# A change to a kernel

A Trainium2 kernel in raw Bass. Each change is traced through the code before it is run; then its result is given, and at the end why.

## The inputs

The reference program's inputs, by name, type and shape:

~~~text
L0_attn_x: float32 [1, 2048, 128]
L0_attn_Wq: float32 [128, 1024]
L0_attn_Wk: float32 [128, 1024]
L0_attn_Wv: float32 [128, 1024]
L0_attn_Wo: float32 [1024, 128]
L0_attn_W_feat: float32 [64, 128]
L0_ffn_Wr1: float32 [128, 32]
L0_ffn_br1: float32 [32]
L0_ffn_Wr2: float32 [32, 8]
L0_ffn_br2: float32 [8]
L0_ffn_Ws1: float32 [128, 512]
L0_ffn_bs1: float32 [512]
L0_ffn_Ws2: float32 [512, 128]
L0_ffn_bs2: float32 [128]
L0_ffn_We1: float32 [8, 128, 512]
L0_ffn_be1: float32 [8, 512]
L0_ffn_We2: float32 [8, 512, 128]
L0_ffn_be2: float32 [8, 128]
~~~

## The kernel

This version passes the check below. Parts that the changes do not touch are left out, as marked.

~~~python
from contextlib import ExitStack
import concourse.bass as bass
import concourse.mybir as mybir
F32 = mybir.dt.float32
F32R = mybir.dt.float32r
U32 = mybir.dt.uint32
I32 = mybir.dt.int32
ALU = mybir.AluOpType
ACT = mybir.ActivationFunctionType
AX = mybir.AxisListType
P = 128
HD = 64
NF = 128
HG = 4
NCHUNK = 16
UNIT = 4
TU = UNIT * P
# ... lines 18 to 20 left out
def build(nc, x, Wq, Wk, Wv, Wo, W_feat, Wr1, br1, Wr2, br2, Ws1, bs1, Ws2, bs2, We1, be1, We2, be2, out):
    T, C = x.shape[1], x.shape[2]
    H = Wq.shape[1] // HD
    NG = H // HG
# ... lines 25 to 27 left out
    E, _, I = We1.shape
    IB = I // P
    TOP = 2
    TILES = TOP * NCHUNK + E - 1
    SHIFT = P.bit_length() - 1
    RING = 3
# ... lines 34 to 36 left out
    x_slots = nc.dram_tensor("x_slots", (TILES * P, C), F32, kind="Internal").ap()
    y_slots = nc.dram_tensor("y_slots", (TILES * P, C), F32, kind="Internal").ap()
    with ExitStack() as ctx:
        def sb(name, shape, dt=F32):
            return ctx.enter_context(nc.sbuf_tensor(name, shape, dt))
        def sem(name):
            return ctx.enter_context(nc.semaphore(name))
        x_sb = sb("x_sb", [P, NCHUNK, C])
        xn = sb("xn", [P, NCHUNK, C])
        xT_hi = sb("xT_hi", [P, T], F32R)
        xT_lo = sb("xT_lo", [P, T], F32R)
# ... lines 48 to 52 left out
        minus_mean = sb("minus_mean", [P, NCHUNK])
        w_raw = sb("w_raw", [P, 3, GW])
# ... lines 55 to 64 stand in the diff
        hid = area[:, 0:2 * I * UNIT].rearrange("p (s b t) -> p s b t", s=2, b=IB)
        v1 = sb("v1", [P, 2, UNIT, HG, EV])
        causal = sb("causal", [P, P])
        den = sb("den", [P, HG])
# ... lines 69 to 72 left out
        small = sb("small", [P, used])
        probs = small[:, places["probs"]].rearrange("p (h q) -> p h q", h=HG)
        k_tok = small[:, places["k_tok"]].rearrange("p (h f) -> p h f", h=HG)
        state = small[:, places["state"]].rearrange("p (s h e) -> p s h e", s=2, h=HG)
        y = small[:, places["y"]].rearrange("p (h d) -> p h d", h=HG)
        yT = small[:, places["yT"]].rearrange("p (b t) -> p b t", b=2)
# ... lines 79 to 85 stand in the diff
        br1_c = sb("br1_c", [R, 1])
        wr2 = sb("wr2", [R + 1, E])
        gate = sb("gate", [P, NCHUNK, E])
# ... lines 89 to 92 left out
        top_e = sb("top_e", [P, NCHUNK, 2])
        tp = sb("tp", [P, 2, NCHUNK])
# ... lines 95 to 101 stand in the diff
        upto = sb("upto", [P, NCHUNK, E])
        count_i = sb("count_i", [P, E], I32)
        tiles_of = sb("tiles_of", [P, E])
        tile_end = sb("tile_end", [P, E])
        slot_base = sb("slot_base", [P, E])
        slot_f = sb("slot_f", [P, TOP, NCHUNK])
        slot = sb("slot", [P, TOP, NCHUNK], U32)
        iota_t = sb("iota_t", [P, TILES, E - 1])
        expert_f = sb("expert_f", [P, TILES])
        expert = sb("expert", [P, TILES], I32)
        wtokT = sb("wtokT", [P, P])
        be2_bd = sb("be2_bd", [P, NCHUNK, C])
        bs2_b = sb("bs2_b", [P, C])
# ... lines 115 to 123 stand in the diff
        got = e1_raw[:, :, :].rearrange("p a (b k c) -> p (a b) k c", b=2, k=TOP)
        bank = [ctx.enter_context(nc.psum_tensor(f"bank{i}", [P, 512], F32)) for i in range(8)]
        PROJ, VY, FEAT, SCORE, KTOK, OUT, STATE = bank[0], bank[1], bank[2:4], bank[4], bank[5], bank[6], bank[7]
# ... lines 127 to 133 stand in the diff
        bd_zero = sem("bd_zero")
        half_done = sem("half_done")
        var_done, eps_done, pow_done, rstd_done = sem("var_done"), sem("eps_done"), sem("pow_done"), sem("rstd_done")
        r_split = sem("r_split")
        w_hi_done = [sem("wq_hi_done"), sem("wk_hi_done"), sem("wv_hi_done")]
        w_split = [sem("wq_split"), sem("wk_split"), sem("wv_split")]
        hi_done = sem("hi_done")
        e1_split = sem("e1_split")
        xn_done, xn_half_done = sem("xn_done"), sem("xn_half_done")
        xt_ready, xhi_done, xlo_done = sem("xt_ready"), sem("xhi_done"), sem("xlo_done")
        dve = sem("dve")
# ... lines 145 to 151 stand in the diff
        outp_ready, y_done = sem("outp_ready"), sem("y_done")
        vy_ready, v_done, yt_ready, yt_done = sem("vy_ready"), sem("v_done"), sem("yt_ready"), sem("yt_done")
        den_done, lgs_done = sem("den_done"), sem("lgs_done")
        st_ready, st_done, s_added = sem("st_ready"), sem("st_done"), sem("s_added")
        chosen_done, rank_ready, rank_done, slots_done = sem("chosen_done"), sem("rank_ready"), sem("rank_done"), sem("slots_done")
        experts_done, scattered, zeroed = sem("experts_done"), sem("scattered"), sem("zeroed")
        xg_in = [sem(f"xg_in{i}") for i in range(RING)]
        h_ready, h_done = sem("h_ready"), sem("h_done")
        o_ready, o_done = sem("o_ready"), sem("o_done")
        t_placed, t_ready, t_hi, t_lo = sem("t_placed"), sem("t_ready"), sem("t_hi"), sem("t_lo")
        l1_ready, l1_biased, l1_done = sem("l1_ready"), sem("l1_biased"), sem("l1_done")
        ht_ready, ht_done = sem("ht_ready"), sem("ht_done")
        l2_ready, l2_done = sem("l2_ready"), sem("l2_done")
        stored, gathered, combined = sem("stored"), [sem(f"gathered{i}") for i in range(4)], sem("combined")
        g_done, m_done, res_done = sem("g_done"), sem("m_done"), sem("res_done")
        block = ctx.enter_context(nc.Block())
        FEAT_AHEAD, PROJ_AHEAD = 4, 5
        def group_0(step, after, between):
            for i in range(-PROJ_AHEAD, NCHUNK):
                step(0, i, NCHUNK)
                between(i)
            after(0)
        def other_groups(eng, step, after, between, first_chunk):
            end = NG * NCHUNK
            for i in range(-PROJ_AHEAD, 0):
                step(1, i, end)
            first_chunk()
            with eng.Fori(1, NG - 1) as g:
                for i in range(NCHUNK):
                    step(g, i, end)
                after(g)
            for i in range(NCHUNK):
                step(NG - 1, i, end)
                between(i)
            after(NG - 1)
        def proj_bank(i):
            return SCORE if i < 0 and (i + PROJ_AHEAD) % 2 else PROJ
        def ahead(g, i, by, end):
            return i + by >= 0 and not (isinstance(g, int) and g * NCHUNK + i + by >= end)
# ... lines 191 to 193 left out
        def over_tiles(eng, turn):
# ... lines 195 to 197 left out
            with eng.Fori(0, last // RING) as r:
                for k in range(RING):
                    turn(r * RING + k, k)
            for s in range(last, TILES):
                turn(s, s % RING)
# ... lines 203 to 209 stand in the diff
            for u in range(NU):
                sp.dma_start(x_sb[:, u * UNIT:(u + 1) * UNIT, :], x_d[:, u * UNIT:(u + 1) * UNIT, :]).then_inc(x_in[u], 16)
            for j, (src, arrived) in enumerate(((Wq, w_in[0]), (Wk, w_in[1]), (Wv, w_in[2]))):
                sp.dma_start(w_raw[:, j, :], src[:, 0:GW]).then_inc(arrived, 16)
            sp.wait_ge(bd_zero, 1)
            sp.dma_start(wr1[:, 0:R], Wr1).then_inc(r_in, 16)
# ... lines 216 to 246 stand in the diff
                             x_slots[m * per * P:(m + 1) * per * P, :].rearrange("(n p) c -> p n c", p=P)).then_inc(xg_in[m], 16)
            with sp.Fori(1, NG - 1) as g:
                for j, src in enumerate((Wq, Wk, Wv)):
                    sp.wait_ge(w_split[j], g + 1)
                    sp.dma_start(w_raw[:, j, :], src[:, bass.ds((g + 1) * GW, GW)]).then_inc(w_in[j], 16)
            for u in range(NU):
                sp.wait_ge(res_done, u + 1)
                sp.dma_start(out_d[:, u * UNIT:(u + 1) * UNIT, :], x_sb[:, u * UNIT:(u + 1) * UNIT, :]).then_inc(out_done, 16)
            sp.wait_ge(out_done, 16 * NU)
        @block.gpsimd
        def _(pool):
            nc.gpsimd.memset(ident[:, :], 0.0).then_inc(consts_done, 1)
            pool.wait_ge(consts_done, 1)
# ... lines 260 to 274 left out
            for u in range(NU):
                part = slice(u * UNIT, (u + 1) * UNIT)
                pool.wait_ge(var_done, u + 1)
                nc.gpsimd.tensor_scalar(rstd[:, part], mean_var[:, part, 1], LN_EPS, None, ALU.add).then_inc(eps_done, 1)
                pool.wait_ge(eps_done, u + 1)
                nc.gpsimd.tensor_tensor(rstd[:, part], rstd[:, part], minus_half[:, part], ALU.pow).then_inc(pow_done, 1)
            nc.gpsimd.affine_select(out=before[:, :], in_=before[:, :], compare_op=ALU.is_gt, fill=0.0, base=0,
                                    pattern=[[1, P]], channel_multiplier=-1).then_inc(consts_done, 1)
            splits = [0]
            def split(hi, lo, raw):
                nc.gpsimd.tensor_copy(hi, raw).then_inc(hi_done, 1)
                splits[0] += 1
                pool.wait_ge(hi_done, splits[0])
                return nc.gpsimd.tensor_tensor(lo, raw, hi.bitcast(F32), ALU.subtract)
# ... lines 289 to 317 stand in the diff
                nc.tensor.matmul(dst, l_hi, r_hi, start=start, stop=False)
                nc.tensor.matmul(dst, l_hi, r_lo, start=False, stop=False)
                return nc.tensor.matmul(dst, l_lo, r_hi, start=False, stop=stop)
            pe.wait_ge(consts_done, 2)
# ... lines 322 to 328 left out
            def step(g, i, end):
# ... lines 330 to 332 left out
                if attends:
# ... lines 334 to 339 left out
                    if i < NCHUNK - 1:
                        for h in range(HG):
                            last = nc.tensor.transpose(KTOK[:, h * P:(h + 1) * P],
                                                       phi[:, u, 1, h, c * P:(c + 1) * P], ident[:, :])
                        last.then_inc(ktok_ready, 1)
                def feature(h):
# ... lines 346 to 356 stand in the diff
                    if b == 0 and t0 == 0:
# ... lines 358 to 367 stand in the diff
                def values():
                    j = (i + FEAT_AHEAD) % NCHUNK
                    if j == 0:
                        pe.wait_ge(w_split[2], g + (i + FEAT_AHEAD) // NCHUNK + 1)
                    if i > -FEAT_AHEAD:
                        pe.wait_ge(v_done, n + FEAT_AHEAD)
# ... lines 374 to 376 left out
                if i < 0:
                    if g == 0 and i == -PROJ_AHEAD:
                        pe.wait_ge(xlo_done, 1)
                    if g == 0 and i == -PROJ_AHEAD + 1:
                        pe.wait_ge(xlo_done, NU)
# ... lines 382 to 398 stand in the diff
                        pe.wait_ge(v_done, n + UNIT)
                    for h in range(HG):
# ... lines 401 to 428 left out
            def after(g):
                output(g, NCHUNK - 1, OUT)
            def between(i):
                u = i + PROJ_AHEAD
                if u < NU:
                    if u == 0:
                        pe.wait_ge(r_split, 1)
                    if u == NU - 1:
                        pe.wait_ge(rh_done, 1)
                    pe.wait_ge(xlo_done, u + 1)
                    mm3(router_bank[u][:, :], wr1_hi, wr1_lo, xT_hi[:, u * TU:(u + 1) * TU],
                        xT_lo[:, u * TU:(u + 1) * TU]).then_inc(rh_ready, 1)
                if u == NU:
                    pe.wait_ge(half_done, 1)
                    pe.wait_ge(rh_done, NU)
                    for n in range(NCHUNK):
                        last = nc.tensor.matmul(STATE[:, n * E:(n + 1) * E],
                                                hr[:, n * P:(n + 1) * P], wr2[:, :], start=True, stop=True)
                    last.then_inc(lg_ready, 1)
                    pe.wait_ge(lg_done, 1)
                if i == 9:
                    pe.wait_ge(chosen_done, 1)
                    nc.tensor.matmul(KTOK[:, 0:P], before[:, :], wtmp[:, :, :], start=True, stop=True)
                    nc.tensor.matmul(KTOK[:, P:2 * P], ones[:, :], wtmp[:, :, :], start=True,
                                     stop=True).then_inc(rank_ready, 1)
                    pe.wait_ge(rank_done, 1)
            pe.wait_ge(wo_in, 16)
# ... lines 456 to 466 stand in the diff
                for b in range(IB):
                    if u > 0:
# ... lines 469 to 475 stand in the diff
                    shared_first(u + 1)
                pe.wait_ge(h_done, (u + 1) * IB)
                if u >= 2:
                    pe.wait_ge(o_done, u - 1)
                dst = bank[4 + u % 2]
                nc.tensor.matmul(dst[:, :], wtokT[:, :], be2_bd[:, u * UNIT:(u + 1) * UNIT, :], start=True,
                                 stop=False, skip_group_check=True)
                for c in range(UNIT):
                    for b in range(IB):
                        last = nc.tensor.matmul(dst[:, c * P:(c + 1) * P], hid[:, u % 2, b, c * P:(c + 1) * P],
# ... lines 486 to 491 stand in the diff
                return pe.snap(experts[k], min_val=0, max_val=E - 1)
            def turn(s, k):
# ... lines 494 to 498 left out
                if within(s, X_AHEAD):
# ... lines 500 to 502 left out
                    nc.tensor.transpose(bank[3][:, 0:P], x_ring[:, k, :], ident[:, :]).then_inc(t_ready, 1)
                if within(s, L1_AHEAD):
                    kk = (k + L1_AHEAD) % RING
# ... lines 506 to 513 stand in the diff
                    pe.reg_load(experts[k], expert[0:1, bass.ds(s + X_AHEAD, 1)])
                if within(s, 0):
                    pe.wait_ge(ht_done, s + 1)
# ... lines 517 to 521 left out
            pe.wait_ge(l1_done, TILES)
            other_groups(pe, step, after, nothing, lambda: pe.wait_ge(l2_done, TILES))
        @block.scalar
        def _(act):
# ... lines 526 to 549 left out
            def step(g, i, end):
                n = g * NCHUNK + i
                if i in RESPLIT and not isinstance(g, int):
                    j, slots = RESPLIT[i]
                    act.wait_ge(w_in[j], g * 16 + 32)
                    act.wait_ge(vy_ready if j == 2 else proj_ready, g * NCHUNK + slots)
                    nc.scalar.copy(w_hi[:, j, :], w_raw[:, j, :]).then_inc(w_hi_done[j], 1)
                if 0 <= i < NCHUNK - 1:
                    act.wait_ge(ktok_ready, g * (NCHUNK - 1) + (i + 1))
                    nc.scalar.copy(k_tok[:, :, :], KTOK[:, :]).then_inc(ktok_done, 1)
                def features(h):
                    b, u = i % UNIT, (i + FEAT_AHEAD) // UNIT % 2
                    act.wait_ge(feat_ready, n * 2 + (2 * FEAT_AHEAD + h + 1))
                    nc.scalar.activation(phi[:, u, b // 2, b % 2 * 2 + h, :], FEAT[h][:, :], ACT.Exp).then_inc(phi_done, 1)
                def values():
                    act.wait_ge(vy_ready, n + FEAT_AHEAD + 1)
                    if i >= 0:
                        act.wait_ge(yt_ready, n + 1)
                    if i == -FEAT_AHEAD:
# ... lines 569 to 587 stand in the diff
                if i >= 0:
                    act.wait_ge(yt_ready, n + 1)
                    nc.scalar.copy(yT[:, :, :], VY[:, GW:2 * GW]).then_inc(yt_done, 1)
            def after(g):
                pass
            def between(i):
                u = i + PROJ_AHEAD
                if u < NU:
                    act.wait_ge(rh_ready, u + 1)
                    nc.scalar.activation(hr[0:R, u * TU:(u + 1) * TU], router_bank[u][0:R, :], ACT.Relu,
                                         bias=br1_c[:, :]).then_inc(rh_done, 1)
                if i == 2:
                    act.wait_ge(lgs_done, 1)
                    nc.scalar.activation(gate[:, :, :], gate[:, :, :], ACT.Exp).then_inc(ex_done, 1)
                if i == 5:
                    act.wait_ge(d_done, 1)
                    nc.scalar.activation(row2[:, :], row2[:, :], ACT.Exp, scale=0.5).then_inc(e2x_done, 1)
# ... lines 605 to 619 left out
            def turn(s, k):
# ... lines 621 to 626 left out
                if within(s, L1_AHEAD):
                    kk = (k + L1_AHEAD) % RING
                    act.wait_ge(l1_biased, s + (L1_AHEAD + 1))
                    nc.scalar.activation(h_tile[:, kk, :], h_tile[:, kk, :], ACT.Silu).then_inc(l1_done, 1)
            over_tiles(act, turn)
            def gate_steps(i):
                if i == GATE_STEP:
                    act.wait_ge(combined, NCHUNK)
                    nc.scalar.activation(acc[:, :, :], acc[:, :, :], ACT.Silu).then_inc(g_done, 1)
            other_groups(act, step, after, gate_steps, lambda: None)
        @block.vector
        def _(vec):
            chain = [0]
            def link(ins):
# ... lines 641 to 648 stand in the diff
                for n in range(u * UNIT, (u + 1) * UNIT):
                    last = nc.vector.bn_stats(stats[:, n, :], x_sb[:, n, :])
                link(last)
# ... lines 652 to 654 left out
            def scale(u):
                part = slice(u * UNIT, (u + 1) * UNIT)
                vec.wait_ge(pow_done, u + 1)
                nc.vector.scalar_tensor_tensor(minus_mean[:, part], mean_var[:, part, 0], -1.0, rstd[:, part],
                                               ALU.mult, ALU.mult).then_inc(rstd_done, 1)
# ... lines 660 to 663 left out
            def low_part(u):
                vec.wait_ge(xhi_done, u + 1)
                t = slice(u * TU, (u + 1) * TU)
                nc.vector.tensor_tensor(xT_lo[:, t], bank[u][:, :], xT_hi[:, t].bitcast(F32),
                                        ALU.subtract).then_inc(xlo_done, 1)
# ... lines 669 to 677 left out
            vec.wait_ge(w_hi_done[0], 1)
            nc.vector.tensor_tensor(w_lo[:, 0, :], w_raw[:, 0, :], w_hi[:, 0, :].bitcast(F32),
# ... lines 680 to 685 stand in the diff
                                        ALU.subtract).then_inc(w_split[j], 1)
            def step(g, i, end):
                n = g * NCHUNK + i
                if i in RESPLIT and not isinstance(g, int):
                    j = RESPLIT[i][0]
                    vec.wait_ge(w_hi_done[j], g + 2)
                    nc.vector.tensor_tensor(w_lo[:, j, :], w_raw[:, j, :], w_hi[:, j, :].bitcast(F32),
                                            ALU.subtract).then_inc(w_split[j], 1)
                if i >= 0:
                    vec.wait_ge(score_ready, n + 1)
                    nc.vector.tensor_tensor(probs[:, :, :], SCORE[:, :].rearrange("p (h q) -> p h q", q=P),
# ... lines 697 to 705 stand in the diff
                    nc.vector.tensor_scalar(den[:, :], o[:, :, HD], NF * EPS, None, ALU.add).then_inc(den_done, 1)
                    vec.wait_ge(den_done, n * 2 + 1)
                    nc.vector.reciprocal(den[:, :], den[:, :]).then_inc(den_done, 1)
                    vec.wait_ge(den_done, n * 2 + 2)
                    nc.vector.tensor_tensor(y[:, :, :], o[:, :, 0:HD], den[:, :].unsqueeze(2).to_broadcast([P, HG, HD]),
                                            ALU.mult).then_inc(y_done, 1)
                    vec.wait_ge(st_ready, g * (NCHUNK + 1) + (i + 1))
                    if i > 0:
                        gather(i - 1, STATE)
                    if i < NCHUNK - 1:
                        new, old = state[:, (i + 1) % 2, :, :], state[:, i % 2, :, :]
                        delta = STATE[:, 0:HG * EV].rearrange("p (h e) -> p h e", e=EV)
                        if i == 0:
                            nc.vector.tensor_copy(new, delta).then_inc(st_done, 1)
                        else:
                            vec.wait_ge(st_done, g * (NCHUNK - 1) + i)
                            nc.vector.tensor_tensor(new, delta, old, ALU.add).then_inc(st_done, 1)
            def gather(i, src):
                nc.vector.tensor_tensor(s_sum[:, i, :], src[:, 384:384 + C], s_sum[:, i, :], ALU.add).then_inc(s_added, 1)
            def after(g):
                vec.wait_ge(st_ready, g * (NCHUNK + 1) + (NCHUNK + 1))
                gather(NCHUNK - 1, OUT)
# ... lines 728 to 733 stand in the diff
                if i == 1:
                    vec.wait_ge(lg_done, 1)
                    link(nc.vector.tensor_reduce(row1[:, :], gate[:, :, :], AX.X, ALU.max))
                    nc.vector.tensor_tensor(gate[:, :, :], gate[:, :, :], bc(row1[:, :]), ALU.subtract).then_inc(lgs_done, 1)
                if i == 3:
                    vec.wait_ge(ex_done, 1)
# ... lines 740 to 760 left out
                if i == 9:
# ... lines 762 to 781 left out
                    nc.vector.tensor_copy(slot[:, :, :], slot_f[:, :, :]).then_inc(slots_done, 1)
                if i == 10:
                    link(nc.vector.tensor_tensor(iota_t[:, :, :], iota_t[:, :, :],
                                                 tile_end[:, 0:E - 1].unsqueeze(1).to_broadcast([P, TILES, E - 1]), ALU.is_ge))
                    link(nc.vector.tensor_reduce(expert_f[:, :], iota_t[:, :, :], AX.X, ALU.add))
                    nc.vector.tensor_copy(expert[:, :], expert_f[:, :]).then_inc(experts_done, 1)
                    for k in range(TOP):
# ... lines 789 to 801 stand in the diff
                nc.vector.tensor_tensor(acc[:, u * UNIT:(u + 1) * UNIT, :],
# ... lines 803 to 808 stand in the diff
                if within(s, L1_AHEAD):
                    kk = (k + L1_AHEAD) % RING
                    of = nc.vector.value_load(expert[0:1, bass.ds(s + L1_AHEAD, 1)], min_val=0, max_val=E - 1)
                    vec.wait_ge(l1_ready, s + (L1_AHEAD + 1))
                    nc.vector.tensor_tensor(h_tile[:, kk, :], bank[kk][:, :], e1_b[:, bass.ds(of, 1), :], ALU.add).then_inc(l1_biased, 1)
                if within(s, X_AHEAD):
                    vec.wait_ge(t_hi, s + (X_AHEAD + 1))
                    nc.vector.tensor_tensor(xg_lo[:, k, :], bank[3][:, 0:P], xg_hi[:, k, :].bitcast(F32),
                                            ALU.subtract).then_inc(t_lo, 1)
                if within(s, PLACE_AHEAD):
                    nc.vector.tensor_copy(x_ring[:, (k + PLACE_AHEAD) % RING, :],
                                          x_tiles[:, bass.ds(s + PLACE_AHEAD, 1), :]).then_inc(t_placed, 1)
                if within(s, 0):
                    vec.wait_ge(l2_ready, s + 1)
                    nc.vector.tensor_copy(y_tiles[:, bass.ds(s, 1), :], bank[5 + k][:, 0:C]).then_inc(l2_done, 1)
            over_tiles(vec, turn)
            def finish(u):
                part = slice(u * UNIT, (u + 1) * UNIT)
                nc.vector.tensor_tensor(s_sum[:, part, :], s_sum[:, part, :], acc[:, part, :], ALU.mult).then_inc(m_done, 1)
# ... lines 828 to 844 stand in the diff
NAMES = ['L0_attn_x', 'L0_attn_Wq', 'L0_attn_Wk', 'L0_attn_Wv', 'L0_attn_Wo', 'L0_attn_W_feat',
         'L0_ffn_Wr1', 'L0_ffn_br1', 'L0_ffn_Wr2', 'L0_ffn_br2', 'L0_ffn_Ws1', 'L0_ffn_bs1', 'L0_ffn_Ws2',
# ... lines 847 to 861 left out
~~~

## The check

Each version is built for the chip and then run in the instruction-level simulator with its race detector on. The run must end, and the outputs must be finite and agree with the reference within bounds. A version can fail by a data race, a semaphore race, a deadlock, NaN or inf, wrong values, a read of memory that it has not written, or a refusal by the build. The simulator fills memory that was never written with NaN and refuses most reads of bytes that still belong to an earlier tile. The race detector takes semaphore waits and drains, with what follows from them, as order. Queue order serves between TensorE's matmuls and transposes, except in the row-tile case below; on another engine it does not order a compute instruction's write after an earlier compute instruction's read, whatever the distance. It also counts as data races, when nothing orders them, two engines on one PSUM bank and 32-partition quadrant, reads included; two matmuls from different row tiles of one tiling mode into one bank and quadrant; and two Pool instructions in which different Q7 cores both read or both write the same 16 partitions, the cores being counted from each operand's start partition. A wait on an engine's compute instruction covers its earlier compute instructions. Most reads of SBUF or PSUM bytes last written under another tensor's name are refused, padding included.

## Change 1, to the kernel above

~~~diff
--- before.py
+++ after.py
@@ -55,10 +55,10 @@
         w_hi = sb("w_hi", [P, 3, GW], F32R)
         w_lo = sb("w_lo", [P, 3, GW], F32R)
         wo = sb("wo", [P, H * HD // P, C])
-        wf_q = sb("wf_q", [P, 2, NF])
-        area = sb("area", [P, 5 * HG * TU])
+        wf_hi = sb("wf_hi", [P, 2, NF], F32R)
+        wf_lo = sb("wf_lo", [P, 2, NF], F32R)
+        area = sb("area", [P, max(4 * HG * TU, 2 * TILES * C)])
         phi = area[:, 0:4 * HG * TU].rearrange("p (u a h t) -> p u a h t", u=2, a=2, h=HG)
-        stack = area[:, 4 * HG * TU:].rearrange("p (s h t) -> p s h t", s=2, h=2)
         hr = area[0:R + 1, 2 * HG * TU:2 * HG * TU + T]
         y_tiles = area[:, 0:TILES * C].rearrange("p (n c) -> p n c", c=C)
         x_tiles = area[:, TILES * C:2 * TILES * C].rearrange("p (n c) -> p n c", c=C)
@@ -79,7 +79,8 @@
         h_tile = small[:, 0:RING * I].rearrange("p (s i) -> p s i", s=RING)
         hT_tile = small[:, RING * I:(RING + 1) * I].rearrange("p (b t) -> p b t", b=IB)
         s_sum = sb("s_sum", [P, NCHUNK, C])
-        wr1 = sb("wr1", [P, P])
+        wr1 = small[:, 0:P]
+        wf_raw = small[:, P:P + 2 * NF].rearrange("p (h f) -> p h f", h=2)
         xg_hi = sb("xg_hi", [P, RING, P], F32R)
         xg_lo = sb("xg_lo", [P, RING, P], F32R)
         wr1_hi, wr1_lo = xg_hi[:, 0, :], xg_lo[:, 0, :]
@@ -95,7 +96,7 @@
         iota_e = sb("iota_e", [P, NCHUNK, E])
         wtok = sb("wtok", [P, NCHUNK, E])
         chosen = sb("chosen", [P, TOP, NCHUNK, E])
-        wtmp = sb("wtmp", [P, NCHUNK, E])
+        wtmp = gate
         before = sb("before", [P, P])
         ones = sb("ones", [P, P])
         ranks = sb("ranks", [P, 2, NCHUNK, E])
@@ -115,9 +116,13 @@
         e1_raw = sb("e1_raw", [P, 2, I])
         e1_hi = sb("e1_hi", [P, E + 1, I], F32R)
         e1_lo = sb("e1_lo", [P, E + 1, I], F32R)
+        EARLY = E + 1 - 4 * TU // I
+        stack_hi = e1_hi[:, EARLY:, :].rearrange("p e i -> p (e i)").rearrange("p (s h t) -> p s h t", s=2, h=2)
+        stack_lo = e1_lo[:, EARLY:, :].rearrange("p e i -> p (e i)").rearrange("p (s h t) -> p s h t", s=2, h=2)
         s1_rows = sb("s1_rows", [P, P])
         s1_b = sb("s1_b", [P, IB])
         e1_b = sb("e1_b", [P, E, I])
+        squares = e1_b[:, 0:2, :]
         e2 = sb("e2", [P, E + 1, IB, C])
         acc = xn
         x_ring = e1_raw[:, 0, 0:RING * C].rearrange("p (s c) -> p s c", c=C)
@@ -127,7 +132,7 @@
         x_in = [sem(f"x_in{i}") for i in range(NU)]
         w_in = [sem("wq_in"), sem("wk_in"), sem("wv_in")]
         wo_in, wf_in = sem("wo_in"), sem("wf_in")
-        r_in, b_in, e2_in, bd_in = sem("r_in"), sem("b_in"), sem("e2_in"), sem("bd_in")
+        r_in, b_in, e2_in, bd_in, e1b_in = sem("r_in"), sem("b_in"), sem("e2_in"), sem("bd_in"), sem("e1b_in")
         e1_in = [sem("e1_in0"), sem("e1_in1")]
         out_done = sem("out_done")
         consts_done = sem("consts_done")
@@ -145,7 +150,9 @@
         rh_ready, rh_done, lg_ready = sem("rh_ready"), sem("rh_done"), sem("lg_ready")
         lg_done, ex_done, d_done, e2x_done = sem("lg_done"), sem("ex_done"), sem("d_done"), sem("e2x_done")
         w_done, wt_ready, wt_done = sem("w_done"), sem("wt_ready"), sem("wt_done")
-        proj_ready, q_copied, q_squared = sem("proj_ready"), sem("q_copied"), sem("q_squared")
+        wf_high, wf_split = sem("wf_high"), sem("wf_split")
+        proj_ready = sem("proj_ready")
+        q_high, q_low, squared, sq_high, sq_half_low, sq_low = sem("q_high"), sem("q_low"), sem("squared"), sem("sq_high"), sem("sq_half_low"), sem("sq_low")
         feat_ready, phi_done = sem("feat_ready"), sem("phi_done")
         score_ready, masked = sem("score_ready"), sem("masked")
         ktok_ready, ktok_done = sem("ktok_ready"), sem("ktok_done")
@@ -203,7 +210,8 @@
         def within(s, by):
             return not isinstance(s, int) or 0 <= s + by < TILES
         RESPLIT = {9: (0, 14), 11: (1, 16), 12: (2, 16)}
-        GATE_STEP = 12
+        GATHERS = {i: (i // 3 * 4 + 2, i // 3 * 4 + 3) if i % 3 == 2 else (i // 3 * 4 + i % 3,) for i in range(NCHUNK // 4 * 3)}
+        GATE_STEP = 13
         ZERO_DMAS = -(-TILES // NCHUNK)
         @block.sync
         def _(sp):
@@ -216,31 +224,37 @@
             sp.dma_start(br1_c[:, :], br1.rearrange("(r a) -> r a", a=1)).then_inc(r_in, 16)
             sp.dma_start(wr2[0:R, :], Wr2).then_inc(r_in, 16)
             sp.dma_start(wr2[R:R + 1, :], br2.rearrange("(a e) -> a e", a=1)).then_inc(r_in, 16)
-            sp.dma_start(wf_q[0:HD, 0, :], W_feat).then_inc(wf_in, 16)
-            sp.dma_start(wf_q[HD:P, 1, :], W_feat).then_inc(wf_in, 16)
+            sp.dma_start(wf_raw[0:HD, 0, :], W_feat).then_inc(wf_in, 16)
+            sp.dma_start(wf_raw[HD:P, 1, :], W_feat).then_inc(wf_in, 16)
             sp.dma_start(wo[:, :, :], Wo.rearrange("(b p) c -> p b c", p=P)).then_inc(wo_in, 16)
             for j, src in enumerate((Wq, Wk, Wv)):
                 sp.wait_ge(w_split[j], 1)
                 sp.dma_start(w_raw[:, j, :], src[:, GW:2 * GW]).then_inc(w_in[j], 16)
+            def first_layer(e):
+                if e >= 2:
+                    sp.wait_ge(e1_split, e - 1)
+                sp.dma_start(e1_raw[:, e % 2, :], Ws1 if e == 0 else We1[e - 1]).then_inc(e1_in[e % 2], 16)
+            first_layer(0)
+            first_layer(1)
             sp.wait_ge(bd_zero, 2)
             slots_by_row = x_slots.rearrange("(p n) c -> p n c", p=P)
             for n in range(0, TILES, NCHUNK):
                 w = min(NCHUNK, TILES - n)
                 sp.dma_start(slots_by_row[:, n:n + w, :], be2_bd[:, 0:w, :]).then_inc(zeroed, 16)
-            for e in range(E + 1):
-                if e >= 2:
-                    sp.wait_ge(e1_split, e - 1)
-                sp.dma_start(e1_raw[:, e % 2, :], Ws1 if e == E else We1[e]).then_inc(e1_in[e % 2], 16)
             sp.dma_start(s1_rows[0:IB, :], bs1.rearrange("(b p) -> b p", p=P)).then_inc(b_in, 16)
             sp.dma_start(bs2_b[:, :], bs2.rearrange("(a c) -> a c", a=1).broadcast_to([P, C])).then_inc(b_in, 16)
-            sp.dma_start(e1_b[:, :, :], be1.rearrange("(a e) i -> a e i", a=1).broadcast_to([P, E, I])).then_inc(b_in, 16)
             sp.dma_start(e2[:, 0:E, :, :], We2.rearrange("e (b p) c -> p e b c", p=P)).then_inc(e2_in, 16)
             sp.dma_start(e2[:, E, :, :], Ws2.rearrange("(b p) c -> p b c", p=P)).then_inc(e2_in, 16)
+            for e in range(2, EARLY + 2):
+                first_layer(e)
             sp.wait_ge(zeroed, 16 * ZERO_DMAS)
             for n in range(NCHUNK):
                 sp.dma_start(be2_bd[n * E:(n + 1) * E, n, :], be2).then_inc(bd_in, 16)
+            for e in range(EARLY + 2, E + 1):
+                first_layer(e)
             sp.wait_ge(scattered, 16 * TOP * NCHUNK)
             sp.wait_ge(s_added, NCHUNK)
+            sp.dma_start(e1_b[:, :, :], be1.rearrange("(a e) i -> a e i", a=1).broadcast_to([P, E, I])).then_inc(e1b_in, 16)
             per = TILES // RING
             for m in range(RING):
                 sp.dma_start(x_tiles[:, m * per:(m + 1) * per, :],
@@ -289,29 +303,74 @@
             pool.wait_ge(r_in, 64)
             split(wr1_hi, wr1_lo, wr1[:, :]).then_inc(r_split, 1)
             nc.gpsimd.memset(v1[:, :, :, :, :], 1.0).then_inc(consts_done, 1)
-            nc.gpsimd.memset(s_sum[:, :, :], 0.0).then_inc(consts_done, 1)
-            nc.gpsimd.memset(be2_bd[:, :, :], 0.0).then_inc(bd_zero, 1)
-            for e in range(E + 1):
+            pool.wait_ge(r_split, 1)
+            pool.wait_ge(consts_done, 5)
+            def step(g, i, end):
+                if ahead(g, i, PROJ_AHEAD, end):
+                    s = (i + PROJ_AHEAD) % 2
+                    slot_end = g * NCHUNK + (i + PROJ_AHEAD + 1)
+                    def low(rows, h):
+                        return nc.gpsimd.tensor_tensor(stack_lo[rows, s, h, :], squares[rows, s, :],
+                                                       stack_hi[rows, s, h, :].bitcast(F32), ALU.subtract)
+                    if not isinstance(slot_end, int) or slot_end > 1:
+                        pool.wait_ge(sq_low, slot_end - 1)
+                    pool.wait_ge(sq_high, slot_end)
+                    low(slice(HD, P), 0).then_inc(sq_half_low, 1)
+                    pool.wait_ge(sq_half_low, slot_end)
+                    low(slice(0, HD), 1).then_inc(sq_low, 1)
+            def scatter(k, n):
+                nc.gpsimd.indirect_dma_start(x_slots, bass.IndirectOffsetOnAxis(ap=slot[:, k, n:n + 1], axis=0),
+                                             xn[:, n, :], None).then_inc(scattered, 16)
+            SCATTER_STEP, PER_STEP = 10, 2
+            def first_layer(e):
                 pool.wait_ge(e1_in[e % 2], 16 * (e // 2 + 1))
                 split(e1_hi[:, e, :], e1_lo[:, e, :], e1_raw[:, e % 2, :]).then_inc(e1_split, 1)
-            pool.wait_ge(slots_done, 1)
-            pool.wait_ge(zeroed, 16 * ZERO_DMAS)
-            for n in range(NCHUNK):
-                for k in range(TOP):
-                    nc.gpsimd.indirect_dma_start(x_slots, bass.IndirectOffsetOnAxis(ap=slot[:, k, n:n + 1], axis=0),
-                                                 xn[:, n, :], None).then_inc(scattered, 16)
+            def between(i):
+                if -1 <= i < EARLY + 1:
+                    pool.wait_ge(sq_low, i + PROJ_AHEAD + 1)
+                if i == -1:
+                    nc.gpsimd.memset(s_sum[:, :, :], 0.0).then_inc(consts_done, 1)
+                    pool.wait_ge(consts_done, 6)
+                if i == 0:
+                    nc.gpsimd.memset(be2_bd[:, :, :], 0.0).then_inc(bd_zero, 1)
+                    pool.wait_ge(bd_zero, 2)
+                if 1 <= i < EARLY + 1:
+                    first_layer(i - 1)
+                    pool.wait_ge(e1_split, i)
+                if i >= SCATTER_STEP:
+                    if i == SCATTER_STEP:
+                        pool.wait_ge(slots_done, 1)
+                        pool.wait_ge(zeroed, 16 * ZERO_DMAS)
+                    first = (i - SCATTER_STEP) * PER_STEP
+                    for n in range(first, min(first + PER_STEP, NCHUNK)):
+                        for k in range(TOP):
+                            scatter(k, n)
+            def after(g):
+                pass
+            group_0(step, after, between)
+            pool.wait_ge(s_added, NCHUNK)
+            pool.wait_ge(sq_low, NCHUNK)
+            for e in range(EARLY, E + 1):
+                first_layer(e)
+                for n in range((NCHUNK - SCATTER_STEP) * PER_STEP, NCHUNK):
+                    if (n - EARLY) % (E + 1 - EARLY) == e - EARLY:
+                        for k in range(TOP):
+                            scatter(k, n)
             by_tile = y_slots.rearrange("(n p) c -> p n c", p=P)
             with pool.Fori(0, TILES // RING) as r:
                 pool.wait_ge(l2_done, r * RING + RING)
                 at = bass.ds(r * RING, RING)
                 nc.gpsimd.dma_start(by_tile[:, at, :], y_tiles[:, at, :]).then_inc(stored, 16)
-            pool.wait_ge(stored, 16 * (TILES // RING))
-            for n in range(NCHUNK):
-                if n >= 4:
-                    pool.wait_ge(combined, n - 3)
-                for k in range(TOP):
-                    nc.gpsimd.indirect_dma_start(got[:, n % 4, k, :], None, y_slots,
-                                                 bass.IndirectOffsetOnAxis(ap=slot[:, k, n:n + 1], axis=0)).then_inc(gathered[n % 4], 16)
+            def gather_chunks(i):
+                for n in GATHERS.get(i, ()):
+                    if n == 0:
+                        pool.wait_ge(stored, 16 * (TILES // RING))
+                    if n >= 4:
+                        pool.wait_ge(combined, n - 3)
+                    for k in range(TOP):
+                        nc.gpsimd.indirect_dma_start(got[:, n % 4, k, :], None, y_slots,
+                                                     bass.IndirectOffsetOnAxis(ap=slot[:, k, n:n + 1], axis=0)).then_inc(gathered[n % 4], 16)
+            other_groups(pool, step, after, gather_chunks, lambda: None)
         @block.tensor
         def _(pe):
             def mm3(dst, l_hi, l_lo, r_hi, r_lo, start=True, stop=True):
@@ -346,11 +405,12 @@
                     j = n + FEAT_AHEAD
                     s = (i + FEAT_AHEAD) % 2
                     if h == 0:
-                        pe.wait_ge(q_squared, j + 1)
+                        pe.wait_ge(q_low, j + 1)
+                        pe.wait_ge(sq_low, j + 1)
                     if not isinstance(j, int) or j > 0:
                         pe.wait_ge(phi_done, j * 2 + (h - 1))
-                    nc.tensor.matmul(FEAT[h][:, :], wf_q[:, h, :], stack[:, s, h, :],
-                                     start=True, stop=True).then_inc(feat_ready, 1)
+                    mm3(FEAT[h][:, :], wf_hi[:, h, :], wf_lo[:, h, :], stack_hi[:, s, h, :],
+                        stack_lo[:, s, h, :]).then_inc(feat_ready, 1)
                 def project():
                     b = (i + PROJ_AHEAD) % UNIT
                     t0 = (i + PROJ_AHEAD) % NCHUNK // UNIT * TU
@@ -358,10 +418,9 @@
                         pe.wait_ge(w_split[0], g + (i + PROJ_AHEAD) // NCHUNK + 1)
                     if b == 2 and t0 == 0:
                         pe.wait_ge(w_split[1], g + (i + PROJ_AHEAD) // NCHUNK + 1)
-                    if i >= 0:
-                        pe.wait_ge(q_copied, n + PROJ_AHEAD)
-                    elif i >= 2 - PROJ_AHEAD:
-                        pe.wait_ge(q_copied, n + PROJ_AHEAD - 1)
+                    if i >= 2 - PROJ_AHEAD:
+                        left = n + (PROJ_AHEAD if i >= 0 else PROJ_AHEAD - 1)
+                        pe.wait_ge(q_low, left)
                     cols = slice(b % 2 * P, b % 2 * P + P)
                     mm3(proj_bank(i)[:, :], w_hi[:, b // 2, cols], w_lo[:, b // 2, cols], xT_hi[:, t0:t0 + TU],
                         xT_lo[:, t0:t0 + TU]).then_inc(proj_ready, 1)
@@ -382,17 +441,17 @@
                     project()
                     if ahead(g, i, FEAT_AHEAD, end):
                         values()
+                elif ahead(g, i, PROJ_AHEAD, end):
+                    project()
                 if ahead(g, i, FEAT_AHEAD, end):
                     if i == -FEAT_AHEAD:
-                        pe.wait_ge(wf_in, 32)
+                        pe.wait_ge(wf_split, 1)
                     feature(0)
                 if attends and i > 0:
                     pe.wait_ge(st_done, g * (NCHUNK - 1) + i)
                     for h in range(HG):
                         nc.tensor.matmul(OUT[:, h * EV:(h + 1) * EV], phi[:, u, 0, h, c * P:(c + 1) * P],
                                          state[:, i % 2, h, :], start=(h == 0), stop=False, skip_group_check=True)
-                if i >= 0 and ahead(g, i, PROJ_AHEAD, end):
-                    project()
                 if attends:
                     pe.wait_ge(masked, n + 1)
                     if c == 0:
@@ -456,11 +515,11 @@
             group_0(step, after, between)
             pe.wait_ge(s_added, NCHUNK)
             pe.wait_ge(w_done, 1)
-            pe.wait_ge(b_in, 48)
+            pe.wait_ge(b_in, 32)
             nc.tensor.transpose(bank[0][:, 0:P], wtok[:, :, :], ident[:, :])
             nc.tensor.transpose(bank[0][:, P:2 * P], s1_rows[:, :], ident[:, :]).then_inc(wt_ready, 1)
             pe.wait_ge(wt_done, 1)
-            pe.wait_ge(e1_split, E + 1)
+            pe.wait_ge(e1_split, 1)
             pe.wait_ge(e2_in, 32)
             pe.wait_ge(bd_in, 16 * NCHUNK)
             def shared_first(u):
@@ -469,7 +528,7 @@
                         pe.wait_ge(h_done, (u - 1) * IB + b + 1)
                     cols = slice(b * P, (b + 1) * P)
                     t = slice(u * TU, (u + 1) * TU)
-                    mm3(bank[b][:, :], e1_hi[:, E, cols], e1_lo[:, E, cols], xT_hi[:, t], xT_lo[:, t]).then_inc(h_ready, 1)
+                    mm3(bank[b][:, :], e1_hi[:, 0, cols], e1_lo[:, 0, cols], xT_hi[:, t], xT_lo[:, t]).then_inc(h_ready, 1)
             shared_first(0)
             for u in range(NU):
                 if u + 1 < NU:
@@ -486,6 +545,7 @@
                                                 e2[:, E, b, :], start=False, stop=(b == IB - 1), skip_group_check=True)
                 last.then_inc(o_ready, 1)
             pe.wait_ge(o_done, NU)
+            pe.wait_ge(e1_split, E + 1)
             pe.wait_ge(experts_done, 1)
             experts = [pe.alloc_register(f"pe_expert{k}") for k in range(RING)]
             def expert_of(k):
@@ -506,8 +566,8 @@
                     if not within(s, X_AHEAD):
                         pe.wait_ge(t_lo, s + (L1_AHEAD + 1))
                     of = expert_of(kk)
-                    mm3(bank[kk][:, :], xg_hi[:, kk, :], xg_lo[:, kk, :], e1_hi[:, bass.ds(of, 1), :],
-                        e1_lo[:, bass.ds(of, 1), :]).then_inc(l1_ready, 1)
+                    mm3(bank[kk][:, :], xg_hi[:, kk, :], xg_lo[:, kk, :], e1_hi[:, 1:, :][:, bass.ds(of, 1), :],
+                        e1_lo[:, 1:, :][:, bass.ds(of, 1), :]).then_inc(l1_ready, 1)
                 if within(s, 0):
                     of = expert_of(k)
                 if within(s, X_AHEAD):
@@ -569,19 +629,20 @@
                         act.wait_ge(consts_done, 5)
                     nc.scalar.copy(v1[:, (i + FEAT_AHEAD) // UNIT % 2, i % UNIT, :, 0:HD],
                                    VY[:, 0:GW].rearrange("p (h d) -> p h d", d=HD)).then_inc(v_done, 1)
-                if i >= 0 and ahead(g, i, FEAT_AHEAD, end):
-                    features(0)
                 if ahead(g, i, PROJ_AHEAD, end):
                     s = (i + PROJ_AHEAD) % 2
-                    act.wait_ge(q_copied, n + PROJ_AHEAD + 1)
-                    nc.scalar.activation(stack[HD:P, s, 0, :], stack[0:HD, s, 0, :], ACT.Square)
-                    nc.scalar.activation(stack[0:HD, s, 1, :], stack[HD:P, s, 1, :], ACT.Square).then_inc(q_squared, 1)
+                    act.wait_ge(proj_ready, n + PROJ_AHEAD + 1)
+                    nc.scalar.activation(squares[HD:P, s, :], proj_bank(i)[0:HD, :], ACT.Square)
+                    nc.scalar.activation(squares[0:HD, s, :], proj_bank(i)[HD:P, :], ACT.Square).then_inc(squared, 1)
+                    act.wait_ge(squared, n + PROJ_AHEAD + 1)
+                    nc.scalar.copy(stack_hi[HD:P, s, 0, :], squares[HD:P, s, :])
+                    nc.scalar.copy(stack_hi[0:HD, s, 1, :], squares[0:HD, s, :]).then_inc(sq_high, 1)
                 if i < 0 and ahead(g, i, FEAT_AHEAD, end):
                     values()
                     if g != 0 and i == -FEAT_AHEAD:
                         act.wait_ge(stored, 16 * (TILES // RING))
+                if ahead(g, i, FEAT_AHEAD, end):
                     features(0)
-                if ahead(g, i, FEAT_AHEAD, end):
                     features(1)
                     if i >= 0:
                         values()
@@ -641,8 +702,8 @@
                 chain[0] += 1
                 ins.then_inc(dve, 1)
                 vec.wait_ge(dve, chain[0])
-            nc.vector.memset(wf_q[HD:P, 0, :], -0.5)
-            nc.vector.memset(wf_q[0:HD, 1, :], -0.5)
+            nc.vector.memset(wf_raw[HD:P, 0, :], -0.5)
+            nc.vector.memset(wf_raw[0:HD, 1, :], -0.5)
             nc.vector.memset(hr[R:R + 1, :], 1.0).then_inc(half_done, 1)
             def moments(u):
                 vec.wait_ge(x_in[u], 16)
@@ -680,6 +741,11 @@
                                     ALU.subtract).then_inc(w_split[0], 1)
             for u in range(1, NU):
                 low_part(u)
+            vec.wait_ge(wf_in, 32)
+            nc.vector.tensor_copy(wf_hi[:, :, :], wf_raw[:, :, :]).then_inc(wf_high, 1)
+            vec.wait_ge(wf_high, 1)
+            nc.vector.tensor_tensor(wf_lo[:, :, :], wf_raw[:, :, :], wf_hi[:, :, :].bitcast(F32),
+                                    ALU.subtract).then_inc(wf_split, 1)
             for j in range(1, 3):
                 vec.wait_ge(w_hi_done[j], 1)
                 nc.vector.tensor_tensor(w_lo[:, j, :], w_raw[:, j, :], w_hi[:, j, :].bitcast(F32),
@@ -697,9 +763,16 @@
                                             causal[:, :].unsqueeze(1).to_broadcast([P, HG, P]), ALU.mult).then_inc(masked, 1)
                 if ahead(g, i, PROJ_AHEAD, end):
                     s = (i + PROJ_AHEAD) % 2
-                    vec.wait_ge(proj_ready, n + PROJ_AHEAD + 1)
-                    nc.vector.tensor_copy(stack[0:HD, s, 0, :], proj_bank(i)[0:HD, :])
-                    nc.vector.tensor_copy(stack[HD:P, s, 1, :], proj_bank(i)[HD:P, :]).then_inc(q_copied, 1)
+                    vec.wait_ge(squared, n + PROJ_AHEAD + 1)
+                    heads = ((slice(0, HD), 0), (slice(HD, P), 1))
+                    for rows, h in heads:
+                        last = nc.vector.tensor_copy(stack_hi[rows, s, h, :], proj_bank(i)[rows, :])
+                    last.then_inc(q_high, 1)
+                    vec.wait_ge(q_high, n + PROJ_AHEAD + 1)
+                    for rows, h in heads:
+                        last = nc.vector.tensor_tensor(stack_lo[rows, s, h, :], proj_bank(i)[rows, :],
+                                                       stack_hi[rows, s, h, :].bitcast(F32), ALU.subtract)
+                    last.then_inc(q_low, 1)
                 if i >= 0:
                     vec.wait_ge(outp_ready, n + 1)
                     o = OUT[:, 0:HG * EV].rearrange("p (h e) -> p h e", e=EV)
@@ -728,6 +801,8 @@
             def bc(a, k=E):
                 return a.unsqueeze(2).to_broadcast([P, NCHUNK, k])
             def between(i):
+                if i == 0:
+                    vec.wait_ge(consts_done, 6)
                 if i == -1:
                     vec.wait_ge(lg_ready, 1)
                     nc.vector.tensor_copy(gate[:, :, :], STATE[:, 0:NCHUNK * E]).then_inc(lg_done, 1)
@@ -789,13 +864,13 @@
                         last = nc.vector.tensor_tensor(chosen[:, k, :, :], chosen[:, k, :, :], bc(tp[:, k, :]), ALU.mult)
                     link(last)
                     nc.vector.tensor_tensor(wtok[:, :, :], chosen[:, 0, :, :], chosen[:, 1, :, :], ALU.add).then_inc(w_done, 1)
-            vec.wait_ge(consts_done, 6)
+            vec.wait_ge(consts_done, 5)
             group_0(step, after, between)
             for j in range(3):
                 vec.wait_ge(w_hi_done[j], 2)
                 nc.vector.tensor_tensor(w_lo[:, j, :], w_raw[:, j, :], w_hi[:, j, :].bitcast(F32),
                                         ALU.subtract).then_inc(w_split[j], 1)
-            vec.wait_ge(b_in, 48)
+            vec.wait_ge(b_in, 32)
             vec.wait_ge(scattered, 16 * TOP * NCHUNK)
             for u in range(NU):
                 vec.wait_ge(o_ready, u + 1)
@@ -803,6 +878,7 @@
                                         bank[4 + u % 2][:, :].rearrange("p (n c) -> p n c", c=C),
                                         bs2_b[:, :].unsqueeze(1).to_broadcast([P, UNIT, C]), ALU.add).then_inc(o_done, 1)
             vec.wait_ge(experts_done, 1)
+            vec.wait_ge(e1b_in, 16)
             for m in range(RING):
                 vec.wait_ge(xg_in[m], 16)
             def turn(s, k):
@@ -828,17 +904,18 @@
                 vec.wait_ge(m_done, u + 1)
                 nc.vector.tensor_tensor(x_sb[:, part, :], x_sb[:, part, :], s_sum[:, part, :], ALU.add).then_inc(res_done, 1)
             def combine(i):
-                if 1 <= i < 9:
-                    for n in (2 * i - 2, 2 * i - 1):
-                        vec.wait_ge(gathered[n % 4], 16 * TOP * (n // 4 + 1))
-                        link(nc.vector.scalar_tensor_tensor(acc[:, n, :], got[:, n % 4, 0, :], tp[:, 0, n:n + 1],
-                                                            acc[:, n, :], ALU.mult, ALU.add))
-                        nc.vector.scalar_tensor_tensor(acc[:, n, :], got[:, n % 4, 1, :], tp[:, 1, n:n + 1],
-                                                       acc[:, n, :], ALU.mult, ALU.add).then_inc(combined, 1)
-                if i > GATE_STEP:
-                    if i == GATE_STEP + 1:
-                        vec.wait_ge(g_done, 1)
-                    finish(i - GATE_STEP - 1)
+                for n in GATHERS.get(i - 1, ()):
+                    vec.wait_ge(gathered[n % 4], 16 * TOP * (n // 4 + 1))
+                    link(nc.vector.scalar_tensor_tensor(acc[:, n, :], got[:, n % 4, 0, :], tp[:, 0, n:n + 1],
+                                                        acc[:, n, :], ALU.mult, ALU.add))
+                    nc.vector.scalar_tensor_tensor(acc[:, n, :], got[:, n % 4, 1, :], tp[:, 1, n:n + 1],
+                                                   acc[:, n, :], ALU.mult, ALU.add).then_inc(combined, 1)
+                if i == GATE_STEP + 1:
+                    vec.wait_ge(g_done, 1)
+                    finish(0)
+                    finish(1)
+                if i == GATE_STEP + 2:
+                    finish(2)
             other_groups(vec, step, after, combine, lambda: None)
             vec.wait_ge(s_added, NG * NCHUNK)
             finish(NU - 1)
~~~

### Trace

1. Hunks in order.
- `wf_q` becomes `wf_hi`/`wf_lo` (F32R); `area` shrinks; `stack` goes.
- `wr1`, `wf_raw` become views of `small`; `wtmp = gate`.
- `stack_hi`/`stack_lo` alias `e1_hi`/`e1_lo[:, EARLY:]`; `squares` aliases `e1_b[:, 0:2]`.
- New semaphores `e1b_in`, `wf_high`, `wf_split`, `q_high`, `q_low`, `squared`, `sq_high`, `sq_half_low`, `sq_low`; `GATHERS`; `GATE_STEP` 13.
- SP: `first_layer` loads reordered, Ws1 at index 0; the `e1_b` load moves late.
- Pool: runs `step`, with memsets, splits, scatters and gathers in between.
- PE: `mm3` features; `project` ahead of `feature(0)`; `b_in` 32; `e1_split` 1 early, `E + 1` later; index shift.
- ACT: squares from PSUM, copies to `stack_hi`.
- Vector: `wf` split, `q_high`/`q_low`, moved waits, new `combine`.

2. Sizes. `wtok` transposes as 128 columns, so E = 8. `bank[kk][:, :]` takes one expert row, so I = 512. C = 128, TU = 512, TILES = 39, EARLY = 9 − 4 = 5. `e1_hi[:, 5:9]` holds 2048 elements = 2·2·512. `area` = max(8192, 9984) = 9984, the end of `x_tiles`. SBUF: +1 KiB (`wf_lo`), −1 KiB (`area`), −1 KiB (`wr1`, `wtmp`), so space shrinks.

3. Views of `small`. Are columns 0..383 overwritten while still being read? Pool reads `wr1` up to `r_split`, which PE waits for in `between(-5)`. Vector reads `wf_raw` up to `wf_split`, which PE waits for at i = −4. `probs` and `k_tok` are written after `score_ready` and `ktok_ready` at i = 0, which cover both. The lines that write `wtmp` and last read `gate` are left out.

4. Projection bank. ACT reads it after `proj_ready`. Vector reads it after `squared`, so the two never overlap. PE rewrites it after `q_low >= left`: i = −3 waits for 1 (slot 0, PROJ), i = −1 for 3, i = 0 for 5, i = 10 for 15. SCORE, last used by slot 3, is released by feature j = 3 at i = −1 (`q_low >= 4`). Closed.

5. Reuse of `squares[s]` and `stack_*[s]`. Slot j overwrites slot j − 2. PE step i projects n + 5. Step i − 1 waited `sq_low >= n + 4` and `q_low >= n + 4`, which covers slot n + 3, and issued `feature(0)` on it; the call of `feature(1)` is left out. `proj_ready` carries that order to ACT, then `squared` and `sq_high` carry it to Vector and Pool. For i = −3, slot 2 follows feature 0 at i = −4. Rows: h = 0 rows 0:64 come from Vector, rows 64:128 from ACT and Pool; h = 1 is mirrored. All rows are written.

6. Q7 cores. `low(slice(HD, P), 0)` counts cores 0–3 onto partitions 64–127, where full-width instructions use cores 4–7. Before the first one stand `r_split >= 1` and `consts_done >= 5`. `sq_half_low` and `sq_low` bracket it. The memsets and splits in `between` sit between `sq_low >= i + 6` and `consts_done 6`, `bd_zero 2` or `e1_split >= i`. The late splits precede group 1 through `l2_done`, since PE waited `e1_split >= 9`. No conflict.

7. SP and Pool counts. Pool splits e = 0..4 at i = 1..5. SP loads e = 2..6 waiting `e1_split` 1..5, then e = 7, 8 waiting 6, 7, which Pool gives after `s_added >= 16`. Group 0 needs no SP line beyond that point, so there is no cycle. Scatters: i = 10..15 cover n = 0..11; (n − 5) % 4 sends n = 13, 14, 15, 12 to e = 5, 6, 7, 8. That is 32 DMAs, total 512 = `16 * TOP * NCHUNK`. `b_in` now has two DMAs, matching 32.

8. Late overwrites. Pool writes `e1_hi[:, 5:]`, and SP loads `e1_b`, after `s_added >= 16`. That follows `st_ready`, hence feature 15 and its waits `q_low`, `sq_low >= 16`. In group 1 the stacks and `squares` are rewritten after `pe.wait_ge(l1_done, TILES)`, which covers the `e1_hi` matmuls and Vector's `e1_b` reads. Both directions are ordered.

9. The moved wait `pe.wait_ge(e1_split, E + 1)`. `x_ring = e1_raw[:, 0, 0:RING * C]` is columns 0..383 of slot 0. The last split, e = 8, uses slot 8 % 2 = 0, and its `tensor_tensor(lo, raw, ...)` reads those bytes, incrementing `e1_split` to 9. Vector writes them with `tensor_copy(x_ring[:, (k + PLACE_AHEAD) % RING, :], x_tiles[...])`. Before the change PE waited for all nine splits ahead of `o_ready`, which Vector waits for. What orders the write now?
- `o_ready`: PE has waited only `e1_split >= 1` at that point.
- `experts_done`: Vector's own increment from i = 10.
- `e1b_in`, `xg_in`: SP's highest wait is `e1_split >= 7` (for e = 8), then `scattered` and `s_added`.
- `scattered >= 512`: the n = 12 scatters are issued after the e = 8 split, but Pool's last wait before them is `hi_done`, which covers only the `tensor_copy`. No `pool.wait_ge(e1_split, ...)` follows in this loop, unlike in `between`. The Trainium skill, GPSIMD Engine Reference, states that completion gates only what waits on the instruction's semaphore and does not hold back the next Pool instruction. A DMA's completion therefore says nothing of the subtraction.
- Inside `turn`: PE's transpose consumes `x_ring` to raise `t_ready`, so the first placement has to precede `t_ready`, `t_hi` and `l1_ready`, and the `PLACE_AHEAD` branch holds no wait. PE's `e1_split >= 9` reaches Vector only through those later semaphores.

The first `x_ring` write is unordered with Pool's read of `e1_raw[:, 0, :]`.

10. Gathers. GATHERS = {0:(0), 1:(1), 2:(2,3), 3:(4), … 11:(14,15)}. Pool at i = 3 (n = 4) waits `combined >= 1`, from Vector step 1. At i = 11 (n = 15) it waits 12, from step 9. Vector finishes at step 12, ACT gates at 13, `finish(0)`, `finish(1)` run at 14 and `finish(2)` at 15. The `st_done` wait at i = 14 covers `gather` up to chunk 12. `s_sum` is zeroed at i = −1, and Vector waits `consts_done >= 6` before its first `gather` at i = 1. All met.

11. Weighing. Shapes, counts and operand placements hold, and no wait cycle appears. The fault found is step 9: a Vector write to `x_ring` after a Pool read of `e1_raw` slot 0, with no semaphore path on any schedule. The doubt is whether a Pool-issued DMA's completion is credited as covering the earlier Pool instruction. The `wtmp = gate` alias rests on unseen lines and ranks below. The forecast is a data race at the start of the expert tiles.

Verdict before the run: it fails with a data race (chance of passing: 27 in 100).

### Result

The version failed with a data race.

~~~text
RaceCondition: Single-core race (core 0)
WRITE(e1_raw) without proper synchronization with prior op READ(e1_raw) which is Pool instruction #110, but this WRITE is only synchronized with Pool instructions through #109.
Prior Instruction I-413 :  PL TensorTensor wait:S[hi_done]>=10 out=[dt.float32r@e1_lo_set+4096:[[4608, 128], [1, 512]]] in=[dt.float32@e1_raw_set:[[1024, 128], [1, 512]], dt.float32@e1_hi_set+4096:[[4608, 128], [1, 512]]] op=AluOpType.subtract  update:S[e1_split]++1
Current Instruction I-5569 : DVE TensorCopy wait:S[xg_in2]>=16 out=[dt.float32@e1_raw_set:[[1024, 128], [1, 128]]] in=[dt.float32@area_set+4992:[[9984, 128], [1, 128]]]  update:S[t_placed]++1
~~~

## Trying a fix

Step 9 found this fault: READ(e1_raw) is I-413, the e = 8 subtraction raising `e1_split` to 9; WRITE(e1_raw) is I-5569, the first `x_ring` copy. Vector needs its own `e1_split` wait before the tiles, leaving PE's early start intact.

~~~diff
--- before.py
+++ after.py
@@ -880,4 +880,5 @@
             vec.wait_ge(experts_done, 1)
             vec.wait_ge(e1b_in, 16)
+            vec.wait_ge(e1_split, E + 1)
             for m in range(RING):
                 vec.wait_ge(xg_in[m], 16)
~~~

The ninth `e1_split` increment belongs to the reported subtraction, so every later `x_ring` write follows all splits. Pool reaches it needing only `s_added`, `sq_low` and the SP loads, none of which needs this point of Vector, so no cycle appears. No count or space changes. The remaining risk is a fault hidden later, in the expert tiles, the gathers or the group 1 reuse of the stacks; their printed waits hold, so passing is likely. Chance of passing: 85 in 100.

The patched version failed with a data race.

~~~text
RaceCondition: Serialization hazard (Pool instruction with Q7 core 4 reading SBUF partitions 64-79 then Pool instruction with Q7 core 0 reading SBUF partitions 64-79): the earlier instruction completes at semaphore $201 >= 32 and engine Pool has only waited for $201 >= 0 when the current instruction issues; two Q7 cores both reading, or both writing, the same 16 SBUF partitions at the same time can corrupt data and hang the Pool engine (seen on trn2 hardware). Make the Pool engine wait for the earlier instruction's completion before it issues the current one.
Earlier instruction:
[cut]
~~~

### A second try, on top of the first

The first fault no longer shows; a Pool hazard it hid does. The message is cut before naming its instructions. $201 is most likely `gathered[0]`: chunk 0's two gathers in the last group add 16 each, and the second completes at 32. A gather reads 128 rows of `slot`, so core 4 serves partitions 64-79. The next step's `low(slice(HD, P), 0)` counts core 0 onto them. Its waits, `sq_low` and `sq_high`, leave the gather's count at 0; `combined` is first awaited at i = 3. Change 1 interleaved gathers with `low`, and step 6 passed over them. Chunks gathered at i = 1 to 9 share the slip. Group 0's scatters start after its last `low`. Waiting for each batch inside `gather_chunks` covers every pair.

~~~diff
--- before.py
+++ after.py
@@ -371,4 +371,6 @@
                         nc.gpsimd.indirect_dma_start(got[:, n % 4, k, :], None, y_slots,
                                                      bass.IndirectOffsetOnAxis(ap=slot[:, k, n:n + 1], axis=0)).then_inc(gathered[n % 4], 16)
+                for n in GATHERS.get(i, ()):
+                    pool.wait_ge(gathered[n % 4], 16 * TOP * (n // 4 + 1))
             other_groups(pool, step, after, gather_chunks, lambda: None)
         @block.tensor
~~~

Each batch is complete before Pool issues the next `low`. The count is 32 for each use of a `gathered` semaphore, the same as Vector awaits, and the next increments on it follow both waits. The gathers depend only on `stored` and `combined`, so waiting for them closes no cycle. In the other direction `sq_half_low` already guards the shifted read. The risk is the cut message naming another semaphore, or a plain `stored` DMA being counted likewise. Chance of passing: 84 in 100.

The patched version passed the check.

The run confirms that both waits together pass, not each alone, and not on a chip. The order is real, so both hazards are cured. Pool gives up overlapping its gathers with later work. At i = 10 and 11 no `low` follows, so those waits are spare; waiting just before `low(slice(HD, P), 0)` would do too. Try 1's "their printed waits hold" was false for the gathers. Try 2's 32 is only what each use adds to a `gathered` semaphore: the count awaited, by Vector too, is `16 * TOP * (n // 4 + 1)`, which runs from 32 to 128.

## Why change 1 failed

The check decides the first fault: only semaphore waits and drains order a write after another engine's read, and a later DMA's completion does not cover a compute instruction that Pool issued earlier and had neither waited for nor drained. In the passing kernel `pe.wait_ge(e1_split, E + 1)` stood ahead of `o_ready`, through which Vector inherited it.

The second fault has its own rule in the check: two Pool instructions in which different Q7 cores both read the same 16 partitions need a wait for the earlier one or an explicit drain between them. That an indirect DMA's read of its offsets counts as such a read is inferred, since the message is cut before its instructions, and borne out by the pass. Before the change Pool ran no shifted instruction among its gathers.

The Trainium skill, GPSIMD Engine Reference, says completion does not hold back the next Pool instruction; if a chip lacks the first order too, `e1_lo[:, 8, :]` is at stake. Two DMA completions lie between and likely hide it (not run).

The trace in hindsight. Step 9 decided the first result, and step 11's doubt is settled: the check does not credit a scatter's completion as covering the earlier subtraction. Step 6's "No conflict" was wrong: it weighed the shifted `low` against memsets and splits, not against the gathers' reads of `slot`. Step 10's "All met" covered counts alone. The `wtmp = gate` alias, ranked lower, stands in the patched version, so the check accepts it. Step 3 rested on left-out lines (`places`, the users of `wtmp`), step 5 on the unseen `feature(1)` call, and step 9 on the unseen start of `over_tiles`. Step 2 inferred its shapes; the first message confirms them.

To carry over. When a wait on a producer's full count is lowered or moved later, list every engine that inherited it through other semaphores, above all one that overwrites an alias of the producer's input. To the check, a DMA issued from Pool does not show by its completion that the preceding Pool compute instruction has finished reading, unless Pool waited for that instruction or drained before it issued the DMA. When Pool work with a shifted start partition is interleaved with indirect DMAs, count their offset reads by Q7 core too, and where different cores read the same 16 partitions, let Pool wait for the earlier instruction before it issues the later.
